# A change to a kernel

A Trainium2 kernel in Tile for eight cores. Each change is traced through the code before it is run; then its result is given, and at the end why.

## The inputs

From the reference program:

~~~python
kernel_name = 'mk_metaformer_d1_conv_nhwc256_r2_303303'
~~~

The reference program's inputs, by name, type and shape, before any split over the cores:

~~~text
x: bfloat16 [1, 64, 128, 128]
L0_conv_ln_w: bfloat16 [64, 128, 128]
L0_conv_ln_b: bfloat16 [64, 128, 128]
L0_conv_wq: bfloat16 [128, 64]
L0_conv_wk: bfloat16 [128, 64]
L0_conv_wv: bfloat16 [128, 64]
L0_conv_wb: bfloat16 [4, 64]
L0_conv_wg_w: bfloat16 [128, 64]
L0_conv_wg_b: bfloat16 [128]
L0_conv_wrep_w: bfloat16 [64, 128]
L0_conv_wrep_b: bfloat16 [64]
L0_ffn_Wg: bfloat16 [128, 8]
L0_ffn_bg: bfloat16 [8]
L0_ffn_W1: bfloat16 [8, 128, 512]
L0_ffn_b1: bfloat16 [8, 512]
L0_ffn_W2: bfloat16 [8, 512, 128]
L0_ffn_b2: bfloat16 [8, 128]
~~~

## The kernel

This version passes the check below.

~~~python
from contextlib import ExitStack
import concourse.bass as bass
import concourse.tile as tile
from concourse import mybir
from concourse.libnrt import PhysicalAddress, get_dma_mask_from_physical, logical_to_physical_core_id
from concourse.masks import make_identity
F32 = mybir.dt.float32
BF16 = mybir.dt.bfloat16
AF = mybir.ActivationFunctionType
ALU = mybir.AluOpType
AX = mybir.AxisListType
GROUPS = [list(range(8))]
NODE = 128
PSUM = bass.MemoryType.PSUM
def input_shard_spec():
    every = ("core_a", "core_b", "hbm")
    return {
        "x": (None, None, every, None),
        "L0_conv_ln_w": (None, every, None),
        "L0_conv_ln_b": (None, every, None),
    }
def kernel(tc, ins, outs):
    nc = tc.nc
    out = outs[0]
    V, S, T, G = nc.vector, nc.scalar, nc.tensor, nc.gpsimd
    def w(name):
        return ins["L0_" + name]
    with ExitStack() as es:
        const = es.enter_context(tc.tile_pool(name="const", bufs=1))
        work = es.enter_context(tc.tile_pool(name="work", bufs=2))
        es1 = es.enter_context(ExitStack())
        ps = {"a": es1.enter_context(tc.tile_pool(name="psA", bufs=3, space=PSUM)),
              "b": es1.enter_context(tc.tile_pool(name="psB", bufs=2, space=PSUM))}
        def bankA(shape, dt, name):
            return ps["a"].tile(shape, dt, name=name, tag="a")
        def bankB(shape, dt, name):
            return ps["b"].tile(shape, dt, name=name, tag="b")
        def bankY(shape, dt, name):
            return ps["y"].tile(shape, dt, name=name, tag="y")
        PE, ACT, DVE = mybir.EngineType.PE, mybir.EngineType.Activation, mybir.EngineType.DVE
        es.enter_context(tc.manual_schedule(engines={PE, ACT, DVE, mybir.EngineType.Pool}))
        ones = const.tile([128, 512], BF16, name="ones")
        V.memset(ones[:], 1.0)
        xs = const.tile([128, 8, 128], BF16, name="xs")
        lw = const.tile([128, 8, 128], BF16, name="lw")
        lb = const.tile([128, 8, 128], BF16, name="lb")
        for dst, src in ((xs, ins["x"][0]), (lw, w("conv_ln_w")), (lb, w("conv_ln_b"))):
            for ih in range(2):
                (nc.sync, nc.scalar)[ih].dma_start(out=dst[64 * ih:64 * ih + 64], in_=src[:, 8 * ih:8 * ih + 8, :])
            if dst is xs:
                S.preload_act_table_set("natural_log_exp_and_others")
        wn = const.tile([128, 4, 2, 64], BF16, name="wn")
        wb_n = const.tile([4, 2, 64], BF16, name="wb_n")
        wrep_n = const.tile([64, 128], BF16, name="wrep_n")
        gbr = const.tile([128, 128], BF16, name="gbr")
        rb16 = const.tile([128, 1], BF16, name="rb16")
        b1n = const.tile([32, 128], BF16, name="b1n")
        b2 = const.tile([8, 128], BF16, name="b2")
        Wg = const.tile([128, 8], BF16, name="Wg")
        bg = const.tile([1, 8], BF16, name="bg")
        W1 = const.tile([128, 8, 512], BF16, name="W1")
        W2 = const.tile([128, 8, 4, 128], BF16, name="W2")
        ident = const.tile([128, 128], BF16, name="ident")
        make_identity(nc, ident[:])
        V.memset(gbr[:], 0.0)
        for n, k in ((2, "wq"), (3, "wk"), (None, "wb"), (0, "wv"), (1, "wg_w")):
            G.dma_start(out=wb_n[:] if n is None else wn[:, n],
                        in_=w("conv_" + k)[:, :].unsqueeze(1).broadcast_to([4 if n is None else 128, 2, 64]))
        for ih in range(2):
            nc.sync.dma_start(out=gbr[64 * ih:64 * ih + 1, :], in_=w("conv_wg_b")[:].unsqueeze(0))
        for ih in range(2):
            nc.sync.dma_start(out=rb16[64 * ih:64 * ih + 64], in_=w("conv_wrep_b")[:].unsqueeze(1))
        nc.sync.dma_start(out=wrep_n[:], in_=w("conv_wrep_w")[:, :])
        nc.sync.dma_start(out=Wg[:], in_=w("ffn_Wg")[:, :])
        nc.sync.dma_start(out=bg[:], in_=w("ffn_bg")[:].unsqueeze(0))
        nc.sync.dma_start(out=b1n[:], in_=w("ffn_b1")[:, :].rearrange("e (c p) -> (e c) p", p=128))
        nc.sync.dma_start(out=b2[:], in_=w("ffn_b2")[:, :])
        onesf = const.tile([128, 128], F32, name="onesf")
        V.memset(onesf[:], 1.0)
        mhalf = const.tile([128, 4], F32, name="mhalf")
        V.memset(mhalf[:], -0.5)
        eps1 = const.tile([128, 1], F32, name="eps1")
        V.memset(eps1[:], 1e-6)
        eps2 = const.tile([128, 1], F32, name="eps2")
        V.memset(eps2[:], 1e-5)
        VT = const.tile([128, 16, 4, 33], BF16, name="VT")
        V.memset(VT[:, :, :, 32:33], 1.0)
        nms = const.tile([128, 8, 32], BF16, name="nms")
        V.memset(nms[:], 0.0)
        nmT = const.tile([128, 2, 128], BF16, name="nmT")
        V.memset(nmT[:], 0.0)
        dum = bankB([128, 512], F32, "dum")
        def busy(n, dst=dum[:], cols=512):
            for _ in range(n):
                T.matmul(dst, lhsT=ones[:, 0:128], rhs=ones[:, 0:cols], start=True, stop=True, skip_group_check=True)
        def stats(src, name):
            n = src.shape[1]
            st = work.tile([128, n, 6], F32, name=name + "st")
            mv = work.tile([128, n, 2], F32, name=name + "mv")
            for il in range(n):
                V.bn_stats(out=st[:, il, :], in_=src[:, il, :])
            for il in range(n):
                V.bn_aggr(out=mv[:, il, :], in_=st[:, il, :])
            return mv
        mv = stats(xs, "c")
        ln = work.tile([128, 8], F32, name="ln")
        ve = work.tile([128, 8], F32, name="ve")
        rs = work.tile([128, 8], F32, name="rs")
        wT = const.tile([128, 4, 128], BF16, name="wT")
        wr = const.tile([128, 4, 128], BF16, name="wr")
        wbT = const.tile([128, 4], BF16, name="wbT")
        S.activation(ln[:], mv[:, :, 1], AF.Ln, bias=eps1[:])
        S.activation(rs[:], ln[:], AF.Exp, scale=-0.5)
        busy(11)
        pT = bankB([128, 2, 128], BF16, "pT")
        for n in range(2):
            T.transpose(pT[:, n, :], wn[:, 2 + n, :, :].rearrange("o t c -> o (t c)"), ident[:])
        busy(3)
        pB = bankA([128, 4], BF16, "pB")
        T.transpose(pB[:], wb_n[:].rearrange("o t c -> o (t c)"), ident[0:4, 0:4])
        S.copy(wbT[:], pB[:])
        S.mul(wT[:, 2], pT[:, 0], float(32 ** -0.5))
        S.copy(wT[:, 3], pT[:, 1])
        y2b = work.tile([128, 8], F32, name="y2b")
        y2s = work.tile([128, 1], F32, name="y2s")
        V.tensor_scalar_add(ve[:], mv[:, :, 1], 1e-6)
        V.reciprocal(ve[:], ve[:])
        V.scalar_tensor_tensor(out=y2b[:], in0=ve[:], scalar=1.0, in1=mv[:, :, 1], op0=ALU.mult, op1=ALU.mult, accum_out=y2s[:])
        pv = bankA([16, 1], F32, "pv")
        T.matmul(pv[:], lhsT=onesf[:, 0:16], rhs=y2s[:], start=True, stop=True)
        vmsg = work.tile([16, 1], F32, name="vmsg")
        vall = work.tile([128, 1], F32, name="vall")
        bmsg = const.tile([16, 512], BF16, name="bmsg")
        Ball = const.tile([128, 512], BF16, name="Ball")
        BTall = const.tile([128, 4, 8, 16], BF16, name="BTall")
        yw = const.tile([128, 8, 128], BF16, name="yw")
        nmr = work.tile([128, 8], F32, name="nmr")
        V.scalar_tensor_tensor(out=nmr[:], in0=mv[:, :, 0], scalar=-1.0, in1=rs[:], op0=ALU.mult, op1=ALU.mult)
        pbt0 = bankA([128, 2, 512], F32, "pbt0")
        def bias_mm(src, at, ic):
            for il in range(4 * ic, 4 * ic + 4):
                for ih in range(2):
                    p = slice(64 * ih, 64 * ih + 64)
                    T.matmul(pbt0[:, ih, at + 4 * il:at + 4 * il + 4], lhsT=src[p, il, :], rhs=wbT[p, :], start=True, stop=True)
        for ic in range(2):
            bias_mm(lb, 32, ic)
        Cb = work.tile([128, 2, 32], F32, name="Cb")
        def yrow(il, eng=V):
            if eng is S:
                S.activation(yw[:, il, :], xs[:, il, :], AF.Identity, scale=rs[:, il:il + 1], bias=nmr[:, il:il + 1])
            else:
                eng.tensor_scalar(out=yw[:, il, :], in0=xs[:, il, :], scalar1=mv[:, il, 0:1],
                                  scalar2=rs[:, il:il + 1], op0=ALU.subtract, op1=ALU.mult)
        yrow(0)
        V.tensor_copy(vmsg[:], pv[:])
        yrow(1)
        yrow(3)
        yrow(2, S)
        S.copy(Cb[:], pbt0[:, :, 32:64])
        yrow(5, S)
        yrow(7, S)
        V.tensor_mul(yw[:, 0:4], yw[:, 0:4], lw[:, 0:4])
        yrow(4)
        yrow(6)
        BT = const.tile([128, 4, 16], BF16, name="BT")
        BT2 = const.tile([128, 4, 4, 4], BF16, name="BT2")
        btmsg = const.tile([128, 4, 16], BF16, name="btmsg")
        rg = const.tile([128, 1], F32, name="rg")
        xn = [const.tile([128, 4, 128], BF16, name=f"xn{ic}") for ic in range(2)]
        yr = const.tile([128, 4, 128], F32, name="yr")
        Q = const.tile([128, 16, 128], BF16, name="Q")
        K = const.tile([128, 16, 128], BF16, name="K")
        th = const.tile([128, 16, 128], BF16, name="th")
        def flat(src, p, ic):
            return src[p, 4 * ic:4 * ic + 4, :].rearrange("p a b -> p (a b)")
        pq_ = {}
        def qkv(k):
            for n in range(2):
                if not k:
                    pq_[n] = bankA([128, 2, 512], F32, "pqk")
                for ih in range(2):
                    p = slice(64 * ih, 64 * ih + 64)
                    T.matmul(pq_[n][:, ih], lhsT=(wT, wr)[k][p, 2 + n, :], rhs=flat((lb, yw)[k], p, 0), start=not k, stop=bool(k))
        def qk_out(c, n, eng):
            eng((Q, K)[n][:, 4 * c:4 * c + 4, :].rearrange("p a b -> p (a b)"), pq_[n][:, c // 2])
        def gmm(dst, ih, ic):
            p = slice(64 * ih, 64 * ih + 64)
            T.matmul(dst, lhsT=ones[p, 0:128], rhs=gbr[p, :].unsqueeze(1).broadcast_to([64, 4, 128]),
                     start=True, stop=False, skip_group_check=True)
        def vgmm(dst, n, ih, ic, a):
            p = slice(64 * ih, 64 * ih + 64)
            T.matmul(dst[:, a, :], lhsT=xn[ic][p, a, :], rhs=wT[p, n, :], start=(n == 0), stop=(a == 3 or n == 0),
                     skip_group_check=True)
        def values(ih, ic):
            pvv = bankB([128, 4, 128], F32, "pvv")
            for a in range(4):
                vgmm(pvv, 0, ih, ic, a)
            g = 4 * (2 * ih + ic)
            return lambda: S.copy(VT[:, g:g + 4, :, 0:32], pvv[:].rearrange("p a (h c) -> p a h c", h=4))
        def qk1(c, n):
            ih, ic = divmod(c, 2)
            p = slice(64 * ih, 64 * ih + 64)
            pq = bankB([128, 512], F32, "pq")
            T.matmul(pq[:], lhsT=wT[p, 2 + n, :], rhs=xn[ic][p].rearrange("p a b -> p (a b)"), start=True, stop=True)
            return lambda: S.copy((Q, K)[n][:, 4 * c:4 * c + 4, :].rearrange("p a b -> p (a b)"), pq[:])
        def gates(ih, ic):
            g = 2 * ih + ic
            pgg = bankB([128, 4, 128], F32, "pgg")
            gmm(pgg[:], ih, ic)
            for a in range(4):
                vgmm(pgg, 1, ih, ic, a)
            def rest():
                S.activation(th[:, 4 * g:4 * g + 4], pgg[:], AF.Tanh, scale=0.5)
                gplus(g)
            return rest
        def gplus(g):
            rows = th[:, 4 * g:4 * g + 4].rearrange("p a c -> p (a c)")
            G.tensor_add(rows, rows, ones[:])
        order = (0, 2, 1, 3)
        s1t, s2t, PTt, ot_, o_ = {}, {}, {}, {}, {}
        def hrow(u, z):
            h = 2 * (u % 2) + z
            return h, slice(32 * h, 32 * h + 32)
        def scores(u1, u2, bias1=True, idle=0):
            todo = []
            if u1 is not None:
                s1t[u1] = bankA([128, 2, 4, 128], F32, "sc")
                todo.append((u1, s1t[u1], Q, K))
                busy(idle, s1t[u1][:, 0].rearrange("p a b -> p (a b)"))
            if u2 is not None:
                s2t[u2] = bankA([128, 2, 4, 128], F32, "sc")
                todo.append((u2, s2t[u2], K, Q))
            for a in range(4):
                for u, t, L, R in todo:
                    for z in range(2):
                        h, hp = hrow(u, z)
                        i = 4 * order[u // 2] + a
                        T.matmul(t[:, z, a, :], lhsT=L[hp, i, :], rhs=R[hp, i, :], start=(a == 0), stop=False,
                                 tile_position=(32 * h, 0), skip_group_check=True)
            if bias1:
                biases(u1, u2)
        def biases(u1, u2):
            for r in range(4):
                for z in range(2):
                    if u1 is not None:
                        h, hp = hrow(u1, z)
                        T.matmul(s1t[u1][:, z, :, 32 * r:32 * r + 32], lhsT=BTall[hp, r].rearrange("p q i -> p (q i)"),
                                 rhs=ident[hp, hp].unsqueeze(1).broadcast_to([32, 4, 32]), start=False, stop=True,
                                 tile_position=(32 * h, 0), skip_group_check=True)
                for z in range(2):
                    if u2 is not None:
                        h, hp = hrow(u2, z)
                        T.matmul(s2t[u2][:, z].rearrange("p a (q r i) -> p a q r i", r=4, i=4)[:, :, :, r, :],
                                 lhsT=Ball[hp, 128 * r:128 * r + 128],
                                 rhs=ident[hp, hp].rearrange("p (q i) -> p q i", i=4).unsqueeze(1).broadcast_to([32, 4, 8, 4]),
                                 start=False, stop=False, tile_position=(32 * h, 0), skip_group_check=True)
        wrepT = const.tile([128, 64], BF16, name="wrepT")
        b1T = const.tile([128, 32], F32, name="b1T")
        wrep_p = const.tile([64, 4, 32], BF16, name="wrep_p")
        with tc.collective(replica_groups=GROUPS, shared_outs=[vall[:], Ball[:], BTall[:]], sems=3) as cc:
            inc = cc.remote_dma_broadcast_einops(vall[:], vmsg[:], remote_sem=cc.sems[0], repeat="R p f -> S (R p) f")
            cc.wait_inc(cc.sems[0], inc, acquire=[vall[:]])
            sel8 = const.tile([128, 8], BF16, name="sel8")
            sel = const.tile([128, 8, 128], BF16, name="sel")
            G.tensor_add(sel8[:], ident[:, 0:8], ident[:, 32:40])
            for t in (64, 96):
                G.tensor_add(sel8[:], sel8[:], ident[:, t:t + 8])
            G.tensor_copy(sel[:], sel8[:].unsqueeze(2).broadcast_to([128, 8, 128]))
            G.tensor_copy(wrep_p[:], wrep_n[:].rearrange("o (c h) -> o h c", h=4))
            if True:
                V.tensor_mul(yw[:, 4:8], yw[:, 4:8], lw[:, 4:8])
                pT2 = bankB([128, 2, 128], BF16, "pT")
                for n in range(2):
                    T.transpose(pT2[:, n, :], wn[:, n, :, :].rearrange("o t c -> o (t c)"), ident[:])
                qkv(0)
                pg = bankB([128, 1], F32, "pg")
                T.matmul(pg[:], lhsT=onesf[:], rhs=vall[:], start=True, stop=True)
                S.activation(rg[:], pg[:], AF.Ln, scale=1.0 / (16 * 8192), bias=eps2[:])
                S.activation(rg[:], rg[:], AF.Exp, scale=-0.5)
                S.mul(wr[:, 2:4], wT[:, 2:4], rg[:])
                G.tensor_tensor(out=yr[:], in0=yw[:, 0:4], in1=rg[:].unsqueeze(2).broadcast_to([128, 4, 128]), op=ALU.mult)
                G.tensor_add(xn[0][:], yr[:], lb[:, 0:4])
                for ic in range(2):
                    bias_mm(yw, 0, ic)
                qkv(1)
                S.copy(wT[:, 0:2], pT2[:])
                V.scalar_tensor_tensor(out=BT[:].rearrange("p h (t i) -> p t i h", t=2),
                                       in0=pbt0[:, :, 0:32].rearrange("p t (i h) -> p t i h", h=4), scalar=rg[:],
                                       in1=Cb[:].rearrange("p t (i h) -> p t i h", h=4), op0=ALU.mult, op1=ALU.add)
                V.tensor_copy(BT2[:].rearrange("p r h i -> p h r i"), BT[:].rearrange("p h (r i) -> p h r i", i=4))
                pmv = bankB([128, 4, 16], F32, "pmv")
                for r in range(4):
                    for h in range(4):
                        T.matmul(pmv[32 * h:32 * h + 32, r, :], lhsT=ident[:, 32 * r:32 * r + 32], rhs=BT[:, h, :], start=True,
                                 stop=True, tile_position=(0, 32 * h), skip_group_check=True)
                V.tensor_copy(btmsg[:], pmv[:])
                qk_out(0, 0, S.copy)
                qk_out(0, 1, V.tensor_copy)
                inc2 = cc.remote_dma_broadcast_einops(BTall[:], btmsg[:], remote_sem=cc.sems[1], repeat="R p r i -> S p r R i")
                pbm = bankB([16, 4, 128], BF16, "pbm")
                for r in range(4):
                    T.transpose(pbm[:, r, :], BT2[:, r].rearrange("p h i -> p (h i)"), ident[:])
                last_bmsg = V.tensor_copy(bmsg[:], pbm[:].rearrange("p r k -> p (r k)"))
                inc = cc.remote_dma_broadcast_einops(Ball[:], bmsg[:], remote_sem=cc.sems[2], repeat="R (h i) f -> S (h R i) f",
                                                     sizes={"h": 4})
                qk_out(2, 0, S.copy)
                qk_out(2, 1, S.copy)
                S.preload_act_table_set("exp_and_others")
                V.scalar_tensor_tensor(out=xn[1][:], in0=yw[:, 4:8], scalar=rg[:], in1=lb[:, 4:8], op0=ALU.mult, op1=ALU.add)
                scores(0, None, bias1=False, idle=2)
            cc.wait_inc(cc.sems[1], inc2, acquire=[BTall[:]])
            cc.wait_inc(cc.sems[2], inc, acquire=[Ball[:]])
        for e in range(0, 8, 2):
            for dst, src in ((W1, w("ffn_W1")[e:e + 2].rearrange("e d h -> d e h")),
                             (W2, w("ffn_W2")[e:e + 2].rearrange("e (c p) d -> p e c d", p=128))):
                d = nc.sync.dma_start(out=dst[:, e:e + 2], in_=src)
                tc.add_manual_dep(d.ins, last_bmsg.ins.name,
                                  mybir.DependencyInfo(mybir.DependencyClass.Sync, mybir.DependencyReason.DATA), reason="queue")
        rb = const.tile([128, 1], F32, name="rb")
        G.tensor_copy(rb[:], rb16[:])
        bg4 = const.tile([1, 4, 8], BF16, name="bg4")
        G.tensor_copy(bg4[:], bg[:].unsqueeze(1).broadcast_to([1, 4, 8]))
        t_all = const.tile([128, 8, 128], F32, name="t_all")
        tnT = const.tile([128, 8, 128], BF16, name="tnT")
        wd = const.tile([128, 8, 8], F32, name="wd")
        def mx(u):
            V.tensor_reduce(out=nms[:, u, 0:8].rearrange("p (z i) -> p z i", z=2), in_=s1t[u][:], axis=AX.X, op=ALU.max, negate=True)
        def neg(u):
            for q in range(4):
                p = slice(32 * q, 32 * q + 32)
                V.transpose(out=nmT[p, u % 2, p], in_=nms[p, u, :])
        def ex(u):
            for z in range(2):
                for a in range(4):
                    T.matmul(s2t[u][:, z, a, :], lhsT=sel[:, 4 * z + a, :], rhs=nmT[:, u % 2], start=False, stop=True,
                             skip_group_check=True)
            PTt[u] = work.tile([128, 2, 4, 128], BF16, name="PT")
            S.activation(PTt[u][:], s2t[u][:], AF.Exp)
        def pvmm(u):
            g = order[u // 2]
            po = bankB([128, 4, 2, 33], F32, "po")
            for a in range(4):
                for z in range(2):
                    T.matmul(po[:, a, z, :], lhsT=PTt[u][:, z, a, :], rhs=VT[:, 4 * g + a, hrow(u, z)[0], :], start=True, stop=True)
            return po
        def rzs(u, po):
            rz = work.tile([128, 4, 2], F32, name="rz")
            V.reciprocal(rz[:], po[:, :, :, 32])
            return rz
        def pvout(u, po, rz):
            g = order[u // 2]
            o1 = work.tile([128, 4, 2, 32], BF16, name="o1")
            V.tensor_tensor(out=o1[:], in0=po[:, :, :, 0:32], in1=rz[:].unsqueeze(3).broadcast_to([128, 4, 2, 32]), op=ALU.mult)
            if u % 2 == 0:
                o_[g] = work.tile([128, 4, 4, 32], BF16, name="o", bufs=3)
            hs = slice(2 * (u % 2), 2 * (u % 2) + 2)
            G.tensor_tensor(out=o_[g][:, :, hs, :], in0=o1[:],
                            in1=th[:, 4 * g:4 * g + 4, :].rearrange("p a (h c) -> p a h c", h=4)[:, :, hs, :], op=ALU.mult)
        def otr(*gs, eng=S.copy, bank=bankB):
            pt = bank([128, len(gs), 4, 128], BF16, "pt")
            ot = work.tile([128, len(gs), 4, 128], BF16, name=f"ot{len(gs)}")
            for n, g in enumerate(gs):
                for a in range(4):
                    T.transpose(pt[:, n, a, :], o_[g][:, a].rearrange("p h c -> p (h c)"), ident[:])
                ot_[g] = ot[:, n]
            return lambda: eng(ot[:], pt[:])
        def wrep(ic, bank=bankB, idle=0):
            pr = bank([128, 4, 128], F32, "pr")
            busy(idle, pr[:])
            for ih in range(2):
                T.matmul(pr[64 * ih:64 * ih + 64], lhsT=wrepT[:], rhs=ot_[2 * ih + ic], start=True, stop=True,
                         tile_position=(0, 64 * ih))
            V.scalar_tensor_tensor(out=t_all[:, 4 * ic:4 * ic + 4, :], in0=pr[:], scalar=rb[:],
                                   in1=xs[:, 4 * ic:4 * ic + 4, :], op0=ALU.add, op1=ALU.add)
        def rstd(mv):
            y = work.tile([128, 4], F32, name="ny")
            v = work.tile([128, 4], F32, name="nv")
            G.tensor_scalar_add(v[:], mv[:, :, 1], 1e-5)
            G.tensor_tensor(out=y[:], in0=v[:], in1=mhalf[:], op=ALU.pow)
            return y
        def norm(ic, mv, rs, act=()):
            tn = work.tile([128, 4, 128], BF16, name="tn")
            if act:
                nm = work.tile([128, 4], F32, name="nm")
                V.scalar_tensor_tensor(out=nm[:], in0=mv[:, :, 0], scalar=-1.0, in1=rs[:], op0=ALU.mult, op1=ALU.mult)
            for il in range(4):
                src = t_all[:, 4 * ic + il, :]
                if il in act:
                    S.activation(tn[:, il, :], src, AF.Identity, scale=rs[:, il:il + 1], bias=nm[:, il:il + 1])
                else:
                    V.tensor_scalar(out=tn[:, il, :], in0=src, scalar1=mv[:, il, 0:1], scalar2=rs[:, il:il + 1],
                                    op0=ALU.subtract, op1=ALU.mult)
            return tn
        def tokens(ic, tn, eng, pt=None):
            pt = pt or bankB([128, 4, 128], BF16, "ptn")
            for il in range(4):
                T.transpose(pt[:, il, :], tn[:, il, :], ident[:])
            eng(tnT[:, 4 * ic:4 * ic + 4], pt[:])
        def gate(ic):
            sl = slice(4 * ic, 4 * ic + 4)
            pl = bankB([128, 4, 8], F32, "pl")
            T.matmul(pl[:], lhsT=ones[0:1, 0:128], rhs=bg4[:], start=True, stop=False, skip_group_check=True)
            for il in range(4):
                T.matmul(pl[:, il, :], lhsT=tnT[:, 4 * ic + il, :], rhs=Wg[:], start=False, stop=(il == 3), skip_group_check=True)
            lg = work.tile([128, 4, 8], F32, name="lg")
            V.tensor_copy(lg[:], pl[:])
            mx8 = work.tile([128, 4, 8], F32, name="mx8")
            for il in range(4):
                V.max(out=mx8[:, il, :], in_=lg[:, il, :])
            ms = work.tile([128, 4], F32, name="ms")
            V.tensor_add(ms[:], mx8[:, :, 0], mx8[:, :, 1])
            dl = work.tile([128, 4, 8], F32, name="dl")
            V.scalar_tensor_tensor(out=dl[:], in0=ms[:].unsqueeze(2).broadcast_to([128, 4, 8]), scalar=-0.5, in1=lg[:],
                                   op0=ALU.mult, op1=ALU.add)
            mk = work.tile([128, 4, 8], F32, name="mk")
            V.tensor_tensor(out=mk[:], in0=lg[:], in1=mx8[:, :, 1:2].broadcast_to([128, 4, 8]), op=ALU.is_ge)
            V.tensor_scalar_mul(mk[:], mk[:], 0.5)
            def rest():
                S.activation(dl[:], dl[:], AF.Tanh)
                V.scalar_tensor_tensor(out=wd[:, sl], in0=dl[:], scalar=1.0, in1=mk[:], op0=ALU.add, op1=ALU.mult)
                wdb = work.tile([128, 4, 8], BF16, name="wdb")
                G.tensor_copy(wdb[:], wd[:, sl])
                return wdb
            return rest
        def wdt(wdb):
            pw = bankB([8, 4, 128], BF16, "pw")
            for il in range(4):
                T.transpose(pw[:, il, :], wdb[:, il, :], ident[:])
            wdT = work.tile([8, 4, 128], BF16, name="wdT")
            V.tensor_copy(wdT[:], pw[:])
            return wdT
        def addb2(ic, wdT):
            tsl = t_all[:, 4 * ic:4 * ic + 4, :]
            p2 = bankB([128, 4, 128], F32, "p2")
            for il in range(4):
                T.matmul(p2[:, il, :], lhsT=wdT[:, il, :], rhs=b2[:], start=True, stop=True)
            V.tensor_add(tsl, tsl, p2[:])
        res = const.tile([128, 8, 128], BF16, name="res")
        left = [8] * 8
        class Unit:
            def __init__(self, e, lo, n):
                self.e, self.lo, self.n, self.hs, self.py, self.hold = e, lo, n, [], None, False
            def add(self):
                for r in range(4):
                    b = self.lo + r
                    left[b] -= 1
                    V.scalar_tensor_tensor(out=t_all[:, b, :], in0=self.py[:, r, :], scalar=wd[:, b, self.e:self.e + 1],
                                           in1=t_all[:, b, :], op0=ALU.mult, op1=ALU.add)
            def up(self, c, idle=0):
                e, lo, n = self.e, self.lo, self.n
                ph = bankA([128, n, 128], F32, "ph")
                busy(idle, ph[:])
                for q in range(0, n, 4):
                    m = min(4, n - q)
                    T.matmul(ph[:, q:q + m], lhsT=W1[:, e, 128 * c:128 * c + 128], rhs=tnT[:, lo + q:lo + q + m],
                             start=True, stop=True)
                hh = work.tile([128, n, 128], BF16, name="hh", bufs=10)
                S.activation(hh[:], ph[:], AF.Gelu, bias=b1T[:, 4 * e + c:4 * e + c + 1])
                self.hs.append(hh)
            def down_all(self):
                e, lo, n = self.e, self.lo, self.n
                py = bankY([128, n, 128], F32, "py")
                for k in range(4):
                    for q in range(n):
                        T.matmul(py[:, q, :], lhsT=self.hs[k][:, q, :], rhs=W2[:, e, k, :], start=(k == 0 and q == 0),
                                 stop=(k == 3), skip_group_check=True)
                for q in range(n):
                    left[lo + q] -= 1
                    V.scalar_tensor_tensor(out=res[:, lo + q, :], in0=py[:, q, :], scalar=wd[:, lo + q, e:e + 1],
                                           in1=t_all[:, lo + q, :], op0=ALU.mult, op1=ALU.add)
            def down(self, c):
                e, n = self.e, self.n
                for q in range(n * c // 4, n * (c + 1) // 4):
                    if q % 4 == 0:
                        self.py = bankY([128, min(4, n - q), 128], F32, "py")
                    for k in range(4):
                        T.matmul(self.py[:, q % 4, :], lhsT=self.hs[k][:, q, :], rhs=W2[:, e, k, :], start=(k == 0), stop=(k == 3))
                    if q % 4 == 3 or q == n - 1:
                        if self.hold:
                            continue
                        for r in range(q - q % 4, q + 1):
                            b = self.lo + r
                            left[b] -= 1
                            V.scalar_tensor_tensor(out=(t_all if left[b] else res)[:, b, :], in0=self.py[:, r % 4, :],
                                                   scalar=wd[:, b, e:e + 1], in1=t_all[:, b, :], op0=ALU.mult, op1=ALU.add)
        pieces = ((0, 4), (4, 2), (6, 2))
        evs = [const.tile([128, 8, n * 128], BF16, name=f"every{lo}") for lo, n in pieces]
        def phys(logical, node):
            return logical_to_physical_core_id(logical, node, trn_type="TRN2")
        same = all(phys(c, 0) == phys(c, 1) for c in range(NODE))
        def arms(engine):
            for arm in tc.SwitchCoreId([engine], n=NODE if same else 4 * NODE):
                rank = arm.logical % 8
                node = arm.node_id_4 & 1
                cores = [phys((arm.logical - rank + r) % NODE, node) for r in range(8)]
                yield rank, PhysicalAddress.from_phys(cores[0]), [get_dma_mask_from_physical(c, cores[0]) for c in cores]
        def send(cc, *ks):
            for rank, to, masks in arms(mybir.EngineType.Pool):
                for k in ks:
                    lo, n = pieces[k]
                    cc.remote_dma(evs[k][:, rank, :], res[:, lo:lo + n].rearrange("p a b -> p (a b)"), remote_sem=cc.sems[k],
                                  pid=to.pnc, routing_id=to.rid, dma_engine_mask=masks[rank])
                for k in ks if rank == 0 else ():
                    cc.wait_inc(cc.sems[k], sum(bin(m).count("1") for m in masks), acquire=[evs[k][:]])
        def write(cc, *ks):
            for rank, _, masks in arms(mybir.EngineType.SP):
                for k in ks if rank == 0 else ():
                    lo, n = pieces[k]
                    for ih in range(2):
                        dst = out[0].rearrange("c (r h i) j -> h c r i j", r=8, h=2)[ih][:, :, lo:lo + n, :]
                        nc.sync.dma_start(out=dst, in_=evs[k][64 * ih:64 * ih + 64].rearrange("p r (i j) -> p r i j", i=n))
        with tc.collective(replica_groups=GROUPS, shared_outs=[e[:] for e in evs], sems=3) as cc:
            if True:
                biases(0, None)
                mx(0)
                neg(0)
                scores(1, 0, bias1=False)
                values(0, 0)()
                gates(0, 0)()
                biases(1, 0)
                def small():
                    pWb = bankB([128, 96], BF16, "pWb")
                    T.transpose(pWb[:, 0:64], wrep_p[:].rearrange("o h c -> o (h c)"), ident[0:64, 0:64])
                    T.transpose(pWb[:, 64:96], b1n[:], ident[0:32, 0:32])
                    def rest():
                        S.mul(wrepT[:], pWb[:, 0:64], 0.5)
                        S.copy(b1T[:], pWb[:, 64:96])
                    return rest
                def no():
                    return lambda: None
                pre = (no, lambda: qk1(1, 0), lambda: gates(1, 0), lambda: qk1(3, 1), lambda: values(0, 1), lambda: otr(2),
                       small, no)
                post = (lambda: values(1, 0), lambda: qk1(1, 1), lambda: qk1(3, 0), lambda: gates(0, 1), lambda: otr(0),
                        lambda: gates(1, 1), lambda: values(1, 1), no)
                for u in range(8):
                    if u:
                        scores(u + 1 if u < 7 else None, u)
                    pre[u]()()
                    ex(u)
                    if u:
                        po = pvmm(u - 1)
                    if u < 7:
                        mx(u + 1)
                    if u == 6:
                        wrep(0, bankA)
                    if u and u < 6:
                        rz = rzs(u - 1, po)
                    if u == 6:
                        mv0 = stats(t_all[:, 0:4, :], "t")
                        rs0 = rstd(mv0)
                    if u < 7:
                        neg(u + 1)
                    if u == 7:
                        tn0 = norm(0, mv0, rs0)
                    if u > 5:
                        rz = rzs(u - 1, po)
                    if u:
                        pvout(u - 1, po, rz)
                    post[u]()()
                    if u == 6:
                        keep = bankA([128, 512], F32, "keep")
                        busy(5, keep[:])
                busy(4, keep[:])
                S.preload_act_table_set("gelu_and_others")
                po = pvmm(7)
                ptn = bankA([128, 4, 128], BF16, "ptn")
                tokens(0, tn0, V.tensor_copy, ptn)
                otr(1)()
                pvout(7, po, rzs(7, po))
                es1.close()
                ps.update({t: es.enter_context(tc.tile_pool(name="ps" + n, bufs=2, space=PSUM))
                           for t, n in (("a", "H"), ("b", "M"), ("y", "Y"))})
                units = [Unit(e, 0, 4) for e in range(3)] + [Unit(e, 0, 8) for e in range(3, 8)]
                units += [Unit(e, 4, 4) for e in range(2)] + [Unit(2, 4, 2), Unit(2, 6, 2)]
                last = units[-1]
                units[0].hold = True
                for k, u in enumerate(units):
                    for c in range(4):
                        u.up(c)
                        if k:
                            units[k - 1].down(c)
                        if (k, c) == (0, 1):
                            keep = bankB([128, 512], F32, "keep")
                            busy(1, keep[:])
                            ot3 = otr(3, eng=V.tensor_copy)
                            ot3()
                        if (k, c) == (0, 3):
                            wrep(1)
                            mv1 = stats(t_all[:, 4:8, :], "t")
                            rs1 = rstd(mv1)
                            rest = gate(0)
                        if (k, c) == (1, 2):
                            tn1 = norm(1, mv1, rs1)
                        if (k, c) == (1, 3):
                            wdb = rest()
                        if (k, c) == (4, 1):
                            wdT = wdt(wdb)
                        if (k, c) == (2, 2):
                            tokens(1, tn1, V.tensor_copy)
                            units[0].add()
                        if (k, c) == (4, 3):
                            addb2(0, wdT)
                        if (k, c) == (3, 0):
                            rest = gate(1)
                        if (k, c) == (3, 3):
                            wdb1 = rest()
                        if (k, c) == (9, 0):
                            wdT = wdt(wdb1)
                        if (k, c) == (9, 2):
                            addb2(1, wdT)
                    if u is units[-4]:
                        send(cc, 0)
                        write(cc, 0)
                send(cc, 1)
                last.down_all()
                send(cc, 2)
                write(cc, 1, 2)
~~~

## The check

Each version is built for the chip and then run in the instruction-level simulator with its race detector on. The run must end, and the outputs must be finite and agree with the reference within bounds. A version can fail by a data race, a semaphore race, a deadlock, NaN or inf, wrong values, a read of memory that it has not written, or a refusal by the build. The simulator fills memory that was never written with NaN and refuses most reads of bytes that still belong to an earlier tile. Tile gives a tile its slot at its first write; tiles of one tag take their slots in the order in which the code first writes them, while other ready work may be reordered; a deadlock over slots is found when the kernel is built. The race detector takes semaphore waits and drains, with what follows from them, as order. Queue order serves between TensorE's matmuls and transposes, except in the row-tile case below; on another engine it does not order a compute instruction's write after an earlier compute instruction's read, whatever the distance. It also counts as data races, when nothing orders them, two engines on one PSUM bank and 32-partition quadrant, reads included; two matmuls from different row tiles of one tiling mode into one bank and quadrant; and two Pool instructions in which different Q7 cores both read or both write the same 16 partitions, the cores being counted from each operand's start partition. A wait on an engine's compute instruction covers its earlier compute instructions. Most reads of SBUF or PSUM bytes last written under another tensor's name are refused, padding included.

## Change 1, to the kernel above

~~~diff
--- before.py
+++ after.py
@@ -183,35 +183,45 @@
                     T.matmul(pq_[n][:, ih], lhsT=(wT, wr)[k][p, 2 + n, :], rhs=flat((lb, yw)[k], p, 0), start=not k, stop=bool(k))
         def qk_out(c, n, eng):
             eng((Q, K)[n][:, 4 * c:4 * c + 4, :].rearrange("p a b -> p (a b)"), pq_[n][:, c // 2])
-        def gmm(dst, ih, ic):
-            p = slice(64 * ih, 64 * ih + 64)
-            T.matmul(dst, lhsT=ones[p, 0:128], rhs=gbr[p, :].unsqueeze(1).broadcast_to([64, 4, 128]),
-                     start=True, stop=False, skip_group_check=True)
-        def vgmm(dst, n, ih, ic, a):
-            p = slice(64 * ih, 64 * ih + 64)
-            T.matmul(dst[:, a, :], lhsT=xn[ic][p, a, :], rhs=wT[p, n, :], start=(n == 0), stop=(a == 3 or n == 0),
-                     skip_group_check=True)
-        def values(ih, ic):
-            pvv = bankB([128, 4, 128], F32, "pvv")
+        def pair(name):
+            return [bankB([128, 4, 128], F32, name) for _ in range(2)]
+        def values(ic):
+            pvv = pair("pvv")
             for a in range(4):
-                vgmm(pvv, 0, ih, ic, a)
-            g = 4 * (2 * ih + ic)
-            return lambda: S.copy(VT[:, g:g + 4, :, 0:32], pvv[:].rearrange("p a (h c) -> p a h c", h=4))
-        def qk1(c, n):
-            ih, ic = divmod(c, 2)
-            p = slice(64 * ih, 64 * ih + 64)
-            pq = bankB([128, 512], F32, "pq")
-            T.matmul(pq[:], lhsT=wT[p, 2 + n, :], rhs=xn[ic][p].rearrange("p a b -> p (a b)"), start=True, stop=True)
-            return lambda: S.copy((Q, K)[n][:, 4 * c:4 * c + 4, :].rearrange("p a b -> p (a b)"), pq[:])
-        def gates(ih, ic):
-            g = 2 * ih + ic
-            pgg = bankB([128, 4, 128], F32, "pgg")
-            gmm(pgg[:], ih, ic)
+                for ih in range(2):
+                    p = slice(64 * ih, 64 * ih + 64)
+                    T.matmul(pvv[ih][:, a, :], lhsT=xn[ic][p, a, :], rhs=wT[p, 0, :], start=True, stop=True)
+            def rest():
+                for ih in range(2):
+                    g = 4 * (2 * ih + ic)
+                    S.copy(VT[:, g:g + 4, :, 0:32], pvv[ih][:].rearrange("p a (h c) -> p a h c", h=4))
+            return rest
+        def qk1(n):
+            pq = pair("pq")
+            for ih in range(2):
+                p = slice(64 * ih, 64 * ih + 64)
+                T.matmul(pq[ih][:], lhsT=wT[p, 2 + n, :], rhs=xn[1][p], start=True, stop=True)
+            def rest():
+                for ih in range(2):
+                    g = 4 * (2 * ih + 1)
+                    S.copy((Q, K)[n][:, g:g + 4, :], pq[ih][:])
+            return rest
+        def gates(ic):
+            pgg = pair("pgg")
+            for ih in range(2):
+                p = slice(64 * ih, 64 * ih + 64)
+                T.matmul(pgg[ih][:], lhsT=ones[p, 0:128], rhs=gbr[p, :].unsqueeze(1).broadcast_to([64, 4, 128]),
+                         start=True, stop=False, skip_group_check=True)
             for a in range(4):
-                vgmm(pgg, 1, ih, ic, a)
+                for ih in range(2):
+                    p = slice(64 * ih, 64 * ih + 64)
+                    T.matmul(pgg[ih][:, a, :], lhsT=xn[ic][p, a, :], rhs=wT[p, 1, :], start=False, stop=(a == 3),
+                             skip_group_check=True)
             def rest():
-                S.activation(th[:, 4 * g:4 * g + 4], pgg[:], AF.Tanh, scale=0.5)
-                gplus(g)
+                for ih in range(2):
+                    g = 4 * (2 * ih + ic)
+                    S.activation(th[:, g:g + 4], pgg[ih][:], AF.Tanh, scale=0.5)
+                    gplus(2 * ih + ic)
             return rest
         def gplus(g):
             rows = th[:, 4 * g:4 * g + 4].rearrange("p a c -> p (a c)")
@@ -338,7 +348,7 @@
             S.activation(PTt[u][:], s2t[u][:], AF.Exp)
         def pvmm(u):
             g = order[u // 2]
-            po = bankB([128, 4, 2, 33], F32, "po")
+            po = s2t[u][:, 0].rearrange("p a b -> p (a b)")[:, 0:264].rearrange("p (a z c) -> p a z c", a=4, z=2)
             for a in range(4):
                 for z in range(2):
                     T.matmul(po[:, a, z, :], lhsT=PTt[u][:, z, a, :], rhs=VT[:, 4 * g + a, hrow(u, z)[0], :], start=True, stop=True)
@@ -349,7 +359,7 @@
             return rz
         def pvout(u, po, rz):
             g = order[u // 2]
-            o1 = work.tile([128, 4, 2, 32], BF16, name="o1")
+            o1 = work.tile([128, 4, 2, 32], BF16, name="o1", bufs=3)
             V.tensor_tensor(out=o1[:], in0=po[:, :, :, 0:32], in1=rz[:].unsqueeze(3).broadcast_to([128, 4, 2, 32]), op=ALU.mult)
             if u % 2 == 0:
                 o_[g] = work.tile([128, 4, 4, 32], BF16, name="o", bufs=3)
@@ -515,8 +525,7 @@
                 mx(0)
                 neg(0)
                 scores(1, 0, bias1=False)
-                values(0, 0)()
-                gates(0, 0)()
+                values(0)()
                 biases(1, 0)
                 def small():
                     pWb = bankB([128, 96], BF16, "pWb")
@@ -528,21 +537,21 @@
                     return rest
                 def no():
                     return lambda: None
-                pre = (no, lambda: qk1(1, 0), lambda: gates(1, 0), lambda: qk1(3, 1), lambda: values(0, 1), lambda: otr(2),
-                       small, no)
-                post = (lambda: values(1, 0), lambda: qk1(1, 1), lambda: qk1(3, 0), lambda: gates(0, 1), lambda: otr(0),
-                        lambda: gates(1, 1), lambda: values(1, 1), no)
+                def both():
+                    rests = small(), otr(0, 2)
+                    return lambda: [r() for r in rests]
+                post = (lambda: qk1(0), lambda: qk1(1), lambda: gates(0), lambda: values(1), lambda: gates(1),
+                        both, no, no)
                 for u in range(8):
                     if u:
                         scores(u + 1 if u < 7 else None, u)
-                    pre[u]()()
                     ex(u)
                     if u:
                         po = pvmm(u - 1)
                     if u < 7:
                         mx(u + 1)
                     if u == 6:
-                        wrep(0, bankA)
+                        wrep(0)
                     if u and u < 6:
                         rz = rzs(u - 1, po)
                     if u == 6:
@@ -558,7 +567,7 @@
                         pvout(u - 1, po, rz)
                     post[u]()()
                     if u == 6:
-                        keep = bankA([128, 512], F32, "keep")
+                        keep = bankB([128, 512], F32, "keep")
                         busy(5, keep[:])
                 busy(4, keep[:])
                 S.preload_act_table_set("gelu_and_others")
~~~

### Trace

1. The hunks, in order.
- Helpers: `gmm` and `vgmm` go. `values`, `qk1` and `gates` now take a pair of `bankB` tiles (tag "b", two slots of one 2 KiB bank each), one per `ih`, and interleave the two row halves. They write VT, Q/K and th for groups `2*ih+ic`.
- `pvmm`: `po` is no longer a `bankB` tile. It is the first 264 fp32 columns of bank 0 of `s2t[u]` (tag "a", three slots of two banks).
- `pvout`: `o1` gets `bufs=3`.
- Before the loop: `values(0,0)` and `gates(0,0)` become `values(0)` alone.
- Schedule: `pre` goes and `post` is rewritten. `both` runs `small` and `otr(0, 2)`. `wrep(0)` and `keep` move from `bankA` to `bankB`.

2. The pairs: does any pair put two row tiles in one bank? In `values`, `T.matmul(pvv[ih][:, a, :], lhsT=xn[ic][p, a, :]...` sends rows 0-63 to `pvv[0]` and rows 64-127 to `pvv[1]`. Each is [128,4,128] F32, 2048 bytes, one full bank. The two row tiles therefore sit in different banks; the Trainium skill's PSUM page says that different row tiles are not able to access the same PSUM bank at the same time. A later pair takes a slot only after the ACT copy that frees the earlier tile. `qk1` and `gates` have the same shape. In `gates`, `start=True` comes from the bias matmul over all 512 columns of that half's own bank, and the four accumulations follow in that same bank, so no other group's bits are cleared. This closes.

3. The indices: `values(ic)` has g = 4*(2*ih+ic). For ic=0 that is 0 and 8, so VT blocks 0-3 and 8-11, groups 0 and 2. For ic=1 it is 4 and 12, groups 1 and 3. `qk1(n)` writes g = 4 and 12, the blocks of c=1 and c=3; c=0 and c=2 come from `qk_out`. In `gates`, `th[:, g:g+4]` uses the same multiples of four and `gplus(2*ih+ic)` multiplies by four itself. All agree.

4. `po` inside `s2t[u]`: is the bank still needed? `ex(u)` ends with `S.activation(PTt[u][:], s2t[u][:], AF.Exp)`. `pvmm(u)` uses `PTt[u]` as stationary operand, so it follows that activation. The 264 columns are 4*2*33, 1056 bytes, inside bank 0. Each matmul has `start=True, stop=True` on its own 33 columns, so cleared bits harm nothing. Readers are `rzs` and `pvout` on DVE, behind Tile's dependency. No overlap is left unordered.

5. Slots of tag "a" with the longer life of `s2t`: in trip u the new tiles are s1t[u+1] and s2t[u], while s2t[u-1] still awaits `pvmm(u-1)`. That makes three. s1t[u] was last read by `mx(u)` in trip u-1, and s2t[u-2] by `pvout(u-2)` in trip u-1. At u=1: s1t2 and s2t1 are new, s2t0 is held, s1t0 and s1t1 are done. At u=4: s1t5 and s2t4 are new, s2t3 is held, s1t4 and s2t2 are done. At u=7: only s2t7 is new. After the loop `ptn` takes the slot left by s2t5, with `pvout(5)` already in the code before it. No cycle over slots is found.

6. Slots of tag "b": at u=5 `both` takes `pWb` (192 bytes per partition) and `pt`, which is 2*4*128*2 = 2048 bytes, one bank. Both are written before the rests run, and two slots suffice. At u=6 `pr` waits for the two ACT reads of `pWb`, and `keep` for the copy of `pt`. `busy(4, keep[:])` stays ahead of `otr(1)` in the code. No wait turns back on itself.

7. First readers of VT, Q and K. `pvmm(0)`, in trip 1, reads VT blocks 0-3, written by `values(0)()` before the loop. `pvmm(4)`, in trip 5, has order[2]=1 and reads blocks 4-7, written by `values(1)` in post[3]. `scores(4, 3)`, in trip 3, reads Q and K block 4 onward, written in post[0] and post[1]. These close.

8. First reader of th. Who writes th? Only `S.activation(th[:, g:g + 4], pgg[ih][:], AF.Tanh, scale=0.5)` and then `gplus`, both inside `gates`. No memset of th is in the code. The reader is in `pvout`: `in1=th[:, 4 * g:4 * g + 4, :]...[:, :, hs, :]`.
Trips by hand:
- u=0: no `pvout`; post[0] is `qk1(0)`.
- u=1: `pvout(0, po, rz)` has order[0]=0, so it reads th blocks 0-3, heads 0 and 1; then post[1] is `qk1(1)`.
- u=2: `pvout(1)` reads th blocks 0-3, heads 2 and 3; only then comes post[2], `gates(0)`.
So the two reads for group 0 stand in the code ahead of the first write.

9. Could something run that write earlier? Pool is in `manual_schedule(engines={PE, ACT, DVE, ...Pool})`, and its queue holds the multiply of `pvout(0)`, that of `pvout(1)`, then the two `gplus`. Tile derives dependencies from accesses in code order, so a later tanh becomes a write that must wait for the earlier read, not its producer. The extra buffers of `o1` let DVE run ahead of Pool but do not reverse that relation. The removed `gates(0, 0)()` before the loop was what wrote blocks 0-3 in time. The suspicion stands.

10. The remaining groups. `pvout(2)`, in trip 3, reads th blocks 8-11 after post[2]. `pvout(4)`, in trip 5, reads blocks 4-7 after post[4], `gates(1)`. `otr(0, 2)` in post[5] follows `pvout(3)`, and `wrep(0)` in trip 6 finds `ot_[0]` and `ot_[2]` set. Those are in order.

11. Weighing: slots, banks and row tiles close. The read of th blocks 0-3 by Pool in trips 1 and 2 precedes every write of them, on every schedule. The memory would still be unwritten, so the expected first failure is the read itself, before any value reaches an output. A refusal at build, because th has no slot yet, is the lesser possibility.

Verdict before the run: it reads memory that it has not written, or goes out of bounds (chance of passing: 3 in 100).

### Result

The version read memory that it had not written, or went out of bounds.

~~~text
concourse.bass_interp.WorkerFailure: Worker process crashed during simulation: 1 (exit code 1), 2 (exit code 1), 3 (exit code 1), 4 (exit code 1), 5 (exit code 1), 6 (exit code 1), 7 (exit code 1), 8 (exit code 1)
Worker 1 raised RuntimeError: Attempt to read data for sbuf tensor th_267 (id: 56) accessed memory that's uninitialized
(The other workers' errors are in this exception's `raised`, and on stderr.)
~~~

## Trying a fix

Step 8 found it: the uninitialized `th_267` of the message is `th`, whose blocks 0-3 the Pool multiplies of `pvout(0)` and `pvout(1)` read before `gates(0)` writes them in `post[2]`. A repair can put `gates(0)` ahead of `pvout(0)`; `post[0]` does so.

~~~diff
--- before.py
+++ after.py
@@ -541,5 +541,5 @@
                     rests = small(), otr(0, 2)
                     return lambda: [r() for r in rests]
-                post = (lambda: qk1(0), lambda: qk1(1), lambda: gates(0), lambda: values(1), lambda: gates(1),
+                post = (lambda: gates(0), lambda: qk1(0), lambda: qk1(1), lambda: values(1), lambda: gates(1),
                         both, no, no)
                 for u in range(8):
~~~

`gates(0)` in trip 0 writes groups 0 and 2 of `th` before `pvout(0)` in trip 1. Both `qk1` calls still end in trip 2, before `scores(4, 3)` in trip 3 reads blocks 4-7. Every pair still takes the two slots of tag "b", so no total grows. The failed run need not have reached the later trips, where `po` in `s2t` and the moved `keep` could still hide a fault; that risk is modest. Chance of passing: 88 in 100.

The patched version passed the check.

The patched version passed: with `gates(0)` in `post[0]`, group 0 of `th` is written ahead of both reads, and the later trips also pass (not run on a chip). The patch cures the fault and keeps every pair. It gives up one trip of slack for Q and K. In the forecast's "still end in trip 2" only the word "still" misleads: before the patch the `qk1` calls stood in trips 0 and 1; now they stand in 1 and 2.

## Why change 1 failed

Tile takes dependencies in code order, so a tanh that stands after a read waits for that read instead of feeding it. Before the change `gates(0, 0)()` stood ahead of the loop and wrote blocks 0-3 before trip 1. By the code, a chip would multiply by whatever bytes `th` held, so group 0's result would be wrong (not run).

The trace in hindsight. The verdict before the run was right. Step 8 decided it by running trips 0 to 2 by hand; step 9 excluded a rescue by reordering. Step 11's lesser possibility, a refusal at build, is ruled out by the simulator's message. The slot, bank and row-tile findings of steps 2, 5 and 6 are consistent with the patched version, which reorders `post` alone and passed; the failing run itself settles the slot findings, since a deadlock over slots is found when the kernel is built, but not the row-tile ones. Step 7's trips for Q and K describe the failing version; in the patched version they are written in `post[1]` and `post[2]`, still ahead of `scores(4, 3)`.

To carry over. When a change moves a producer such as `gates` into a per-trip schedule, write out for each trip which blocks the consumers read and whether the producer's call stands earlier in code order, since a later write becomes a dependent of the read.
